# A change to a kernel

A Trainium2 kernel in Tile for eight cores. Each change is traced through the code before it is run; then its result is given, and at the end why.

## The inputs

From the reference program:

~~~python
kernel_name = 'mk_seq_preln_d1_jaxref_r4_5b733f'
~~~

The reference program's inputs, by name, type and shape, before any split over the cores:

~~~text
L0_attn_x: bfloat16 [1, 4096, 256]
L0_attn_w_qkv: bfloat16 [256, 768]
L0_attn_w_out: bfloat16 [256, 256]
L0_ffn_Wg: bfloat16 [8, 256, 256]
L0_ffn_Wu: bfloat16 [8, 256, 256]
L0_ffn_Wd: bfloat16 [8, 256, 256]
L0_ffn_Wr: bfloat16 [256, 8]
L0_ffn_temperature: bfloat16 [1]
~~~

## The kernel

This version passes the check below.

~~~python
import math
import numpy as np
import ml_dtypes
from concourse import bass, mybir
from concourse.libnrt import PhysicalAddress, get_fabric, logical_to_physical_core_id
A = mybir.AluOpType
F = mybir.ActivationFunctionType
X = mybir.AxisListType.X
BF = mybir.dt.bfloat16
F32 = mybir.dt.float32
POOL = mybir.EngineType.Pool
SP = mybir.EngineType.SP
NCORE = 8
TOK = 512
NT = 4
D = 256
H = 16
HD = 16
NE = 8
LOWER = 0.5 - math.log(4.0 / 3.0)
UPPER = 0.5
CENTER = 1.0 / math.e
M = HD + 1
def input_shard_spec():
    return {"L0_attn_x": (None, ("core_a", "core_b", "hbm"), None)}
def _tables():
    half = HD // 2
    inv = (1.0 / 10000.0 ** (np.arange(half, dtype=np.float32) / half)).astype(np.float32)
    fr = np.arange(NCORE * TOK, dtype=np.float32)[:, None] * inv[None, :]
    scale = float(HD ** (-0.25))
    cos = np.cos(fr) * scale
    sin = np.sin(fr) * scale
    cs = np.concatenate([cos, cos, -sin, sin], axis=1)
    cs = cs.reshape(NCORE, NT, 128, 32).transpose(0, 2, 1, 3).reshape(NCORE, 128, NT * 32)
    sel = np.zeros((NCORE, 128, NCORE), np.float32)
    for r in range(NCORE):
        sel[r, :, :r] = 1.0
    percore = np.concatenate([cs, sel], axis=2).astype(ml_dtypes.bfloat16)
    p = np.arange(128)
    ident = np.eye(128)
    caus = (p[:, None] <= p[None, :]) * 1.0
    block = (p[:, None] // HD == np.arange(8 * M)[None, :] // M) * 1.0
    neg = np.where(p[:, None] > p[None, :], -1e30, 0.0)
    cst = np.concatenate([ident, caus, neg, block], axis=1).astype(ml_dtypes.bfloat16)
    par = np.stack([(p // 16) % 2 == 0, (p // 16) % 2 == 1], axis=1)
    tri = np.broadcast_to((np.arange(8)[None, :] < np.arange(8)[:, None]).reshape(1, 64), (128, 64))
    f32c = np.concatenate([par, tri], axis=1).astype(np.float32)
    return percore, cst, f32c
def _zip(*gens):
    gens = [[g, n] for g, n in gens]
    while gens:
        for item in list(gens):
            for _ in range(item[1]):
                try:
                    next(item[0])
                except StopIteration:
                    gens.remove(item)
                    break
def _run(g):
    for _ in g:
        pass
def kernel(tc, ins, outs):
    nc = tc.nc
    V, S, P, T = nc.vector, nc.scalar, nc.gpsimd, nc.tensor
    x_d, out_d = ins["L0_attn_x"], outs[0]
    percore, cst_np, f32_np = _tables()
    t_pc = nc.inline_tensor(percore, name="t_percore")
    t_cst = nc.inline_tensor(cst_np, name="t_cst")
    t_f32 = nc.inline_tensor(f32_np, name="t_f32")
    wsc = nc.dram_tensor("wsc", [2, NE, 256], BF)
    G8 = [list(range(8))]
    with (
        tc.sbuf_pool(name="sb", bufs=1) as sb,
        tc.sbuf_pool(name="wk", bufs=3) as wk,
        tc.psum_pool(name="mm", bufs=4) as mm,
        tc.psum_pool(name="ac", bufs=4) as ac,
    ):
        S.preload_act_table_set("natural_log_exp_and_others")
        xs = sb.tile([128, NT, D], BF, name="xs")
        x_v = x_d[0].rearrange("(c p) d -> p c d", p=128)
        for h in range(2):
            nc.sync.dma_start(out=xs[:, 2 * h : 2 * h + 2], in_=x_v[:, 2 * h : 2 * h + 2])
        cst = sb.tile([128, 3 * 128 + 8 * M], BF, name="cst")
        nc.scalar.dma_start(out=cst[:], in_=t_cst[:, :])
        wqkv = sb.tile([128, 2, 768], BF, name="wqkv")
        nc.scalar.dma_start(out=wqkv[:], in_=ins["L0_attn_w_qkv"].rearrange("(k p) f -> p k f", p=128))
        pid = nc.scalar.partition_id()
        pc = sb.tile([128, NT * 32 + 8], BF, name="pc")
        nc.scalar.dma_start(out=pc[:], in_=t_pc[bass.ds(pid, 1)].rearrange("o p f -> p (o f)"))
        f32c = sb.tile([128, 66], F32, name="f32c")
        nc.sync.dma_start(out=f32c[:], in_=t_f32[:, :])
        wout = sb.tile([128, 2, D], BF, name="wout")
        nc.sync.dma_start(out=wout[:], in_=ins["L0_attn_w_out"].rearrange("(k p) f -> p k f", p=128))
        wr = sb.tile([128, 2, NE], BF, name="wr")
        nc.sync.dma_start(out=wr[:], in_=ins["L0_ffn_Wr"].rearrange("(k p) f -> p k f", p=128))
        tmp_d = ins["L0_ffn_temperature"]
        temp = sb.tile([128, 1], BF, name="temp")
        nc.sync.dma_start(out=temp[:], in_=tmp_d[:].unsqueeze(0).broadcast_to([128, 1]))
        wg = sb.tile([128, NE, 2, 256], BF, name="wg")
        wu = sb.tile([128, NE, 2, 256], BF, name="wu")
        wd = sb.tile([128, NE, 2, 256], BF, name="wd")
        for t, n, s in ((wg, "L0_ffn_Wg", 0), (wu, "L0_ffn_Wu", 0), (wg, "L0_ffn_Wg", 4), (wu, "L0_ffn_Wu", 4)):
            for e in range(s, s + 4, 2):
                nc.sync.dma_start(out=t[:, e : e + 2], in_=ins[n][e : e + 2].rearrange("e (k p) f -> p e k f", p=128))
        for e in range(0, NE, 2):
            nc.sync.dma_start(
                out=wd[:, e : e + 2], in_=ins["L0_ffn_Wd"][e : e + 2].rearrange("e (k p) f -> p e k f", p=128)
            )
        ident = cst[:, 0:128]
        caus = cst[:, 128:256]
        neg = cst[:, 256:384]
        block = cst[:, 384 : 384 + 8 * M]
        par = f32c[:, 0:2]
        tri = f32c[:, 2:66]
        sel = pc[:, NT * 32 : NT * 32 + 8]
        pcv = pc[:, 0 : NT * 32].rearrange("p (c f) -> p c f", f=32)
        wz = sb.tile([128, 512], BF, name="wz")
        V.memset(wz[:], 0.0)
        warm = mm.tile([128, 512], F32, name="warm", tag="mm")
        for _ in range(10):
            T.matmul(warm[:], wz[:, 0:128], wz[:], start=True, stop=True)
        vext = sb.tile([128, NT, H, M], BF, name="vext")
        V.memset(vext[:], 1.0)
        mhalf = sb.tile([128, 2], F32, name="mhalf")
        V.memset(mhalf[:], -0.5)
        eps = sb.tile([128, 1], F32, name="eps")
        V.memset(eps[:], 1e-5)
        xnT = sb.tile([128, 2, TOK], BF, name="xnT")
        kf = sb.tile([128, NT, 256], BF, name="kf")
        qf = sb.tile([128, NT, 256], BF, name="qf")
        qT = sb.tile([128, 2, TOK], BF, name="qT")
        kTm = sb.tile([128, 2, 2, TOK], BF, name="kTm")
        kvl = sb.tile([128, NT, 2, 8 * M], BF, name="kvl")
        tot = sb.tile([128, 2, 8 * M], F32, name="tot")
        cmp_ = sb.tile([128, 2 * M], F32, name="cmp")
        every = sb.tile([128, 8, 2 * M], F32, name="every")
        kvg = sb.tile([128, 2, 8 * M], BF, name="kvg")
        attnT = sb.tile([128, 2, TOK], BF, name="attnT")
        x2 = sb.tile([128, NT, D], F32, name="x2")
        xn2T = sb.tile([128, 2, TOK], BF, name="xn2T")
        lg = sb.tile([128, NT, NE], F32, name="lg")
        hs = sb.tile([128, NE, 2, TOK], BF, name="hs")
        xo = sb.tile([128, NT, D], BF, name="xo")
        wT = sb.tile([NE, 2, 256], BF, name="wT")
        wbc = sb.tile([128, 2, NE, 256], BF, name="wbc")
        gath = sb.tile([128, NT, NCORE, D], BF, name="gath")
        rt_ = sb.tile([128, 1], F32, name="rtmp")
        def hsl(h):
            return slice(h * 256, (h + 1) * 256)
        def csl(c):
            return slice(c * 128, (c + 1) * 128)
        mv1 = sb.tile([128, NT, 2], F32, name="mv1")
        rs1 = sb.tile([128, NT], F32, name="rs1")
        def ln1_stats(c):
            st = wk.tile([128, 6], F32, name="st", bufs=4)
            V.bn_stats(out=st[:], in_=xs[:, c])
            return st
        def ln1_aggr(c, st):
            V.bn_aggr(out=mv1[:, c], in_=st[:])
        def ln1_rstd(h):
            hc = slice(2 * h, 2 * h + 2)
            S.activation(out=rs1[:, hc], in_=mv1[:, hc, 1], func=F.Ln, bias=eps[:])
            S.activation(out=rs1[:, hc], in_=rs1[:, hc], func=F.Exp, scale=-0.5)
        def ln1_norm(c):
            xn = wk.tile([128, D], BF, name="xn", bufs=4)
            V.tensor_scalar(
                out=xn[:], in0=xs[:, c], scalar1=mv1[:, c, 0:1], scalar2=rs1[:, c : c + 1],
                op0=A.subtract, op1=A.mult,
            )
            return xn
        def xt(h, xns):
            tp = mm.tile([128, 2, 2, 128], BF, name="tp", tag="mm")
            for i in range(2):
                for k in range(2):
                    T.transpose(tp[:, k, i], xns[i][:, k * 128 : (k + 1) * 128], ident)
            return tp
        def xt_evac(h, tp, copy):
            copy(out=xnT[:, :, hsl(h)], in_=tp[:].rearrange("p k c t -> p k (c t)"))
        def proj(h, col, name):
            ps = mm.tile([128, 2, 256], F32, name=name, tag="mm")
            for i in range(2):
                for k in range(2):
                    T.matmul(
                        ps[:, i], xnT[:, k, csl(2 * h + i)], wqkv[:, k, col : col + 256],
                        start=(i == 0 and k == 0), stop=k == 1, skip_group_check=True,
                    )
            return ps
        def raw_evac(ps, nm):
            raw = wk.tile([128, 2, 256], BF, name="raw" + nm)
            S.copy(raw[:], ps[:])
            return raw
        def rope_m1(raw, h, nm, eng):
            m1 = wk.tile([128, 2, 256], BF, name="m1" + nm)
            eng.tensor_tensor(
                out=m1[:].rearrange("p c (h j) -> p c h j", j=16),
                in0=raw[:].rearrange("p c (h j) -> p c h j", j=16),
                in1=pcv[:, 2 * h : 2 * h + 2, 0:16].unsqueeze(2).broadcast_to([128, 2, 16, 16]),
                op=A.mult,
            )
            return m1
        def rope_m2(raw, h, nm):
            m2 = wk.tile([128, 2, 256], BF, name="m2" + nm)
            for i in range(2):
                V.tensor_tensor(
                    out=m2[:, i].rearrange("p (h s j) -> p h s j", s=2, j=8),
                    in0=raw[:, i].rearrange("p (h s j) -> p h s j", s=2, j=8)[:, :, ::-1, :],
                    in1=pcv[:, 2 * h + i, 16:32]
                    .rearrange("p (s j) -> p s j", s=2)
                    .unsqueeze(1)
                    .broadcast_to([128, 16, 2, 8]),
                    op=A.mult,
                )
            return m2
        def rope_add(m1, m2, nm):
            xr = wk.tile([128, 2, 256], BF, name="xr" + nm)
            V.tensor_tensor(out=xr[:], in0=m1[:], in1=m2[:], op=A.add)
            return xr
        def rope_exp(xr, nm):
            ex = wk.tile([128, 2, 256], BF, name="ex" + nm)
            S.activation(out=ex[:], in_=xr[:], func=F.Exp)
            return ex
        def elu_p1(xr):
            V.tensor_scalar(out=xr[:], in0=xr[:], scalar1=1.0, scalar2=None, op0=A.add)
        def elu(xr, ex, dst):
            V.tensor_scalar(out=ex[:], in0=ex[:], scalar1=1.0, scalar2=None, op0=A.min)
            V.tensor_tensor(out=dst, in0=xr[:], in1=ex[:], op=A.max)
        def vevac(ps, h):
            S.copy(vext[:, 2 * h : 2 * h + 2, :, 0:16], ps[:].rearrange("p c (h m) -> p c h m", m=16))
        blk2 = block.unsqueeze(1).broadcast_to([128, 2, 8 * M])
        def state(c, kvs, last):
            for hf in range(2):
                T.matmul(
                    kvs[:, hf], kf[:, c, hf * 128 : (hf + 1) * 128],
                    vext[:, c, hf * 8 : hf * 8 + 8].rearrange("p h m -> p (h m)"),
                    start=(c == 0 and hf == 0), stop=c == last, skip_group_check=True,
                )
        def prefix(c, kvs):
            V.tensor_tensor(out=kvl[:, c], in0=kvs[:], in1=blk2, op=A.mult)
        def total(kvs):
            V.tensor_tensor(out=tot[:], in0=kvs[:], in1=blk2, op=A.mult)
            V.tensor_reduce(
                out=cmp_[:].rearrange("p (a m) -> p a m", m=M),
                in_=tot[:].rearrange("p a (h m) -> p a m h", m=M),
                axis=X,
                op=A.add,
            )
        def recv():
            esel = sb.tile([128, 8, 2 * M], F32, name="esel")
            pre = sb.tile([128, 2 * M], F32, name="pre")
            V.tensor_tensor(
                out=esel[:], in0=every[:], in1=sel.unsqueeze(2).broadcast_to([128, 8, 2 * M]), op=A.mult
            )
            V.tensor_reduce(out=pre[:], in_=esel[:].rearrange("p r f -> p f r"), axis=X, op=A.add)
            return V.tensor_tensor(
                out=kvg[:].rearrange("p a (h m) -> p a h m", m=M),
                in0=pre[:].rearrange("p (a m) -> p a m", m=M).unsqueeze(2).broadcast_to([128, 2, 8, M]),
                in1=block.rearrange("p (h m) -> p h m", m=M).unsqueeze(1).broadcast_to([128, 2, 8, M]),
                op=A.mult,
            )
        def tr4(src, h, nm, pool=mm, tag="mm"):
            tp = pool.tile([128, 2, 2, 128], BF, name=nm, tag=tag)
            for k in range(2):
                for i in range(2):
                    T.transpose(tp[:, k, i], src[:, 2 * h + i, k * 128 : (k + 1) * 128], ident)
            return tp[:].rearrange("p k c t -> p k (c t)")
        def kt_evac(h, tp, e):
            S.activation(out=kTm[:, e, :, hsl(h)], in_=tp, func=F.Copy, scale=par[:, e : e + 1])
        def qt_evac(h, tp):
            S.copy(qT[:, :, hsl(h)], tp)
        def smat(c):
            at = wk.tile([128, 4, 4, 128], BF, name="at", bufs=2)
            sps = [mm.tile([128, 4, 128], F32, name="sp", tag="mm") for _ in range(4)]
            n4 = neg.unsqueeze(1).broadcast_to([128, 4, 128])
            for j in range(2):
                T.matmul(sps[j][:], ident, n4, start=True, stop=False, skip_group_check=True)
            for hf in range(2):
                for e in range(2):
                    for j in range(4):
                        pr = slice(32 * j, 32 * j + 32)
                        T.matmul(
                            sps[j][:, hf * 2 + e], kTm[pr, e, hf, csl(c)], qT[pr, hf, csl(c)],
                            start=(j >= 2 and hf == 0 and e == 0), stop=(hf == 1 and e == 1), skip_group_check=True,
                        )
            return at, sps
        def smask(at, sps):
            for j in (2, 3):
                V.tensor_tensor(
                    out=at[:, j], in0=sps[j][:], in1=caus.unsqueeze(1).broadcast_to([128, 4, 128]), op=A.mult
                )
            for j in (0, 1):
                S.activation(out=at[:, j], in_=sps[j][:], func=F.Relu)
        def avmat(c, at):
            av = ac.tile([128, H, M], F32, name="av", tag="ac")
            first = True
            for j in (2, 0, 3, 1):
                for hf in range(2):
                    for e in range(2):
                        h = hf * 8 + j * 2 + e
                        T.matmul(
                            av[:, h], at[:, j, hf * 2 + e], vext[:, c, h],
                            start=first, stop=False, skip_group_check=True,
                        )
                        first = False
            if c:
                inter(c, av, kvl[:, c])
            return av
        def inter(c, av, kv, last=False):
            for hf in range(2):
                T.matmul(
                    av[:, hf * 8 : hf * 8 + 8].rearrange("p h m -> p (h m)"), qT[:, hf, csl(c)], kv[:, hf],
                    start=False, stop=last, skip_group_check=True,
                )
        def norm(c, av):
            dn = wk.tile([128, H], F32, name="dn")
            V.tensor_scalar(out=dn[:], in0=av[:, :, 16], scalar1=1e-6, scalar2=None, op0=A.max)
            V.reciprocal(out=dn[:], in_=dn[:])
            a = wk.tile([128, H, HD], BF, name="attn")
            V.tensor_tensor(
                out=a[:], in0=av[:, :, 0:16], in1=dn[:].unsqueeze(2).broadcast_to([128, H, HD]), op=A.mult
            )
            return a[:].rearrange("p h m -> p (h m)")
        def att_t(c, a):
            tp = mm.tile([128, 2, 128], BF, name="tpa", tag="mm")
            for k in range(2):
                T.transpose(tp[:, k], a[:, k * 128 : (k + 1) * 128], ident)
            S.copy(attnT[:, :, csl(c)], tp[:])
        def oproj(c):
            po = mm.tile([128, D], F32, name="po", tag="mm")
            for hf in range(2):
                T.matmul(po[:], attnT[:, hf, csl(c)], wout[:, hf], start=hf == 0, stop=hf == 1)
            return po
        mv2 = sb.tile([128, NT, 2], F32, name="mv2")
        rs2 = sb.tile([128, NT], F32, name="rs2")
        def resid(c, po):
            V.tensor_tensor(out=x2[:, c], in0=po[:], in1=xs[:, c], op=A.add)
            st = wk.tile([128, 6], F32, name="st2")
            V.bn_stats(out=st[:], in_=x2[:, c])
            V.bn_aggr(out=mv2[:, c], in_=st[:])
            V.tensor_scalar(out=rs2[:, c : c + 1], in0=mv2[:, c, 1:2], scalar1=1e-5, scalar2=None, op0=A.add)
            P.tensor_tensor(out=rs2[:, c : c + 1], in0=rs2[:, c : c + 1], in1=mhalf[:, 0:1], op=A.pow)
        def ln2(c, tp):
            xn2 = wk.tile([128, D], BF, name="xn2")
            V.tensor_scalar(
                out=xn2[:], in0=x2[:, c], scalar1=mv2[:, c, 0:1], scalar2=rs2[:, c : c + 1],
                op0=A.subtract, op1=A.mult,
            )
            for k in range(2):
                T.transpose(tp[:, k, c % 2], xn2[:, k * 128 : (k + 1) * 128], ident)
        def ln2_evac(h, tp):
            S.copy(xn2T[:, :, hsl(h)], tp[:].rearrange("p k c t -> p k (c t)"))
        def logits(h):
            pl = ac.tile([128, 2, NE], F32, name="pl", tag="ac")
            for i in range(2):
                for k in range(2):
                    T.matmul(
                        pl[:, i], xn2T[:, k, csl(2 * h + i)], wr[:, k],
                        start=(i == 0 and k == 0), stop=k == 1, skip_group_check=True,
                    )
            V.tensor_scalar(
                out=lg[:, 2 * h : 2 * h + 2], in0=pl[:], scalar1=rt_[:], scalar2=0.5, op0=A.mult, op1=A.mult
            )
        def gu(h, e):
            g = mm.tile([128, 2, 256], F32, name="g", tag="mm")
            u = mm.tile([128, 2, 256], F32, name="u", tag="mm")
            for t, w in ((g, wg), (u, wu)):
                for i in range(2):
                    for k in range(2):
                        T.matmul(
                            t[:, i], w[:, e, k, i * 128 : (i + 1) * 128], xn2T[:, k, hsl(h)],
                            start=(i == 0 and k == 0), stop=k == 1, skip_group_check=True,
                        )
            sg = wk.tile([128, 2, 256], BF, name="sg")
            S.activation(out=sg[:], in_=g[:], func=F.Silu)
            V.tensor_tensor(out=hs[:, e, :, hsl(h)], in0=u[:], in1=sg[:], op=A.mult)
        def gus(h, es):
            for e in es:
                gu(h, e)
                yield
        def wmul(h, es):
            for e in es:
                V.tensor_tensor(
                    out=hs[:, e, :, hsl(h)], in0=hs[:, e, :, hsl(h)],
                    in1=wbc[:, h, e].unsqueeze(1).broadcast_to([128, 2, 256]), op=A.mult,
                )
                yield
        def rt(name, dt=F32):
            return sb.tile([128, NT, NE], dt, name=name)
        def router():
            inh, d0, d1, w0, zz, fb, th = (rt(n) for n in ("inh", "d0", "d1", "w0", "zz", "fb", "th"))
            t, t2, rk, wb = rt("eta"), rt("etb"), rt("rk"), rt("wb", BF)
            u = sb.tile([128, 2, NT, NE], F32, name="eu")
            pw = sb.tile([128, NT, NE, NE], F32, name="pw")
            pe = sb.tile([128, NT, NE, NE], F32, name="pe")
            s1 = sb.tile([128, NT], F32, name="s1")
            s2 = sb.tile([128, NT], F32, name="s2")
            S.activation(out=th[:], in_=lg[:], func=F.Tanh)
            P.tensor_scalar(out=inh[:], in0=th[:], scalar1=0.5, scalar2=0.5, op0=A.mult, op1=A.add)
            P.tensor_scalar(out=d0[:], in0=inh[:], scalar1=CENTER, scalar2=None, op0=A.subtract)
            yield
            S.activation(out=d1[:], in_=d0[:], func=F.Abs)
            S.activation(out=t[:], in_=d1[:], func=F.Tanh, scale=-5.0)
            S.activation(out=t2[:], in_=d1[:], func=F.Tanh, scale=-0.5 / 0.3)
            P.tensor_scalar(out=u[:, 0], in0=t[:], scalar1=-1.0, scalar2=1.0, op0=A.mult, op1=A.add)
            P.tensor_scalar(out=u[:, 1], in0=t2[:], scalar1=-1.0, scalar2=1.0, op0=A.mult, op1=A.add)
            V.tensor_scalar(out=zz[:], in0=inh[:], scalar1=LOWER, scalar2=None, op0=A.is_ge)
            V.scalar_tensor_tensor(out=zz[:], in0=inh[:], scalar=UPPER, in1=zz[:], op0=A.is_le, op1=A.mult)
            yield
            dj = d1[:].unsqueeze(2).broadcast_to([128, NT, NE, NE])
            de = d1[:].unsqueeze(3).broadcast_to([128, NT, NE, NE])
            trib = tri.rearrange("p (e j) -> p e j", j=8).unsqueeze(1).broadcast_to([128, NT, NE, NE])
            V.tensor_tensor(out=pe[:], in0=dj, in1=de, op=A.is_equal)
            P.tensor_tensor(out=pe[:], in0=pe[:], in1=trib, op=A.mult)
            yield
            V.tensor_tensor(out=pw[:], in0=dj, in1=de, op=A.is_lt)
            P.tensor_tensor(out=pw[:], in0=pw[:], in1=pe[:], op=A.add)
            yield
            V.reciprocal(out=u[:], in_=u[:])
            yield
            V.scalar_tensor_tensor(out=w0[:], in0=t[:], scalar=1.0, in1=u[:, 0], op0=A.add, op1=A.mult)
            V.scalar_tensor_tensor(out=fb[:], in0=t2[:], scalar=1.0, in1=u[:, 1], op0=A.add, op1=A.mult)
            V.tensor_tensor(out=w0[:], in0=w0[:], in1=zz[:], op=A.mult)
            V.tensor_reduce(out=s1[:], in_=w0[:], axis=X, op=A.add)
            yield
            V.tensor_reduce(out=rk[:], in_=pw[:], axis=X, op=A.add)
            V.scalar_tensor_tensor(out=fb[:], in0=rk[:], scalar=1.5, in1=fb[:], op0=A.is_lt, op1=A.mult)
            yield
            V.tensor_scalar(out=s1[:], in0=s1[:], scalar1=1e-8, scalar2=None, op0=A.is_lt)
            P.tensor_tensor(out=fb[:], in0=fb[:], in1=s1[:].unsqueeze(2).broadcast_to([128, NT, NE]), op=A.mult)
            P.tensor_tensor(out=w0[:], in0=w0[:], in1=fb[:], op=A.add)
            yield
            V.tensor_reduce(out=s2[:], in_=w0[:], axis=X, op=A.add)
            V.tensor_scalar(out=s2[:], in0=s2[:], scalar1=1e-8, scalar2=None, op0=A.max)
            V.reciprocal(out=s2[:], in_=s2[:])
            V.tensor_tensor(out=wb[:], in0=w0[:], in1=s2[:].unsqueeze(2).broadcast_to([128, NT, NE]), op=A.mult)
            yield
            tpw = ac.tile([NE, NT, 128], BF, name="tpw", tag="ac")
            for c in range(NT):
                T.transpose(tpw[:, c], wb[:, c], ident)
            S.copy(wT[:], tpw[:].rearrange("e (h c) t -> e h (c t)", h=2))
            for h in range(2):
                nc.sync.dma_start(out=wsc[h], in_=wT[:, h])
            for h in range(2):
                nc.sync.dma_start(out=wbc[:, h], in_=wsc[h].unsqueeze(0).broadcast_to([128, NE, 256]))
            yield
        def down(c, yo):
            y = yo[c // 2][:, c % 2]
            for e in range(NE):
                for i in range(2):
                    T.matmul(
                        y, hs[:, e, i, csl(c)], wd[:, e, i],
                        start=(e == 0 and i == 0 and c % 2 == 0), stop=(e == NE - 1 and i == 1), skip_group_check=True,
                    )
            V.tensor_tensor(out=xo[:, c], in0=y, in1=x2[:, c], op=A.add)
        def send_out(cc, c):
            ov = out_d[0].rearrange("(r c p) d -> p c r d", p=128, c=NT)
            for arm in tc.SwitchCoreId([POOL, SP], n=128):
                r = arm.logical % 8
                if r == 0:
                    nc.sync.dma_start(out=ov[:, c, 0], in_=xo[:, c])
                    cc.wait_inc(cc.sems[1 + c], 7 * 8, acquire=[gath[:, c, 1:8]])
                    nc.sync.dma_start(out=ov[:, c, 1:8], in_=gath[:, c, 1:8])
                else:
                    dst = PhysicalAddress.from_phys(
                        logical_to_physical_core_id(arm.logical - r, arm.node_id_4), node_id=arm.node_id_4
                    )
                    mask = get_fabric().get_dma_mask(arm.pa.rid, int(arm.pa.se_id), dst.rid, int(dst.se_id))
                    engs = [i for i in range(16) if mask >> i & 1][-8:]
                    cc.remote_dma(
                        gath[:, c, r], xo[:, c], remote_sem=cc.sems[1 + c], pid=dst.pnc,
                        routing_id=dst.rid, dma_engine_mask=sum(1 << i for i in engs),
                    )
        def S_copy(out, in_):
            S.copy(out, in_)
        def body(cc):
            st = [ln1_stats(0), ln1_stats(1)]
            ln1_aggr(0, st[0])
            ln1_aggr(1, st[1])
            ln1_rstd(0)
            st += [ln1_stats(2), ln1_stats(3)]
            xn = [ln1_norm(0), ln1_norm(1)]
            ln1_aggr(2, st[2])
            ln1_aggr(3, st[3])
            ln1_rstd(1)
            tpa = xt(0, xn[0:2])
            xt_evac(0, tpa, S_copy)
            V.reciprocal(out=rt_[:], in_=temp[:])
            xn += [ln1_norm(2), ln1_norm(3)]
            tpb = xt(1, xn[2:4])
            xt_evac(1, tpb, V.tensor_copy)
            kp0 = proj(0, 256, "kp")
            rk0 = raw_evac(kp0, "k")
            kp1 = proj(1, 256, "kp")
            vp0 = proj(0, 512, "vp")
            m10, m20 = rope_m1(rk0, 0, "k", V), rope_m2(rk0, 0, "k")
            rk1 = raw_evac(kp1, "k")
            xk0 = rope_add(m10, m20, "k")
            ek0 = rope_exp(xk0, "k")
            qp0 = proj(0, 0, "qp")
            vevac(vp0, 0)
            vp1 = proj(1, 512, "vp")
            elu_p1(xk0)
            m11, m21 = rope_m1(rk1, 1, "k", V), rope_m2(rk1, 1, "k")
            elu(xk0, ek0, kf[:, 0:2])
            xk1 = rope_add(m11, m21, "k")
            ek1 = rope_exp(xk1, "k")
            rq0 = raw_evac(qp0, "q")
            vevac(vp1, 1)
            kvt = ac.tile([128, 2, 8 * M], F32, name="kvt", tag="ac")
            kvs = ac.tile([128, 2, 8 * M], F32, name="kvs", tag="ac")
            qp1 = proj(1, 0, "qp")
            state(0, kvt, 3)
            state(1, kvt, 3)
            state(0, kvs, 2)
            tk0 = tr4(kf, 0, "tpk")
            elu_p1(xk1)
            mq0 = rope_m1(rq0, 0, "q", P)
            rq1 = raw_evac(qp1, "q")
            mq1 = rope_m1(rq1, 1, "q", P)
            nq0 = rope_m2(rq0, 0, "q")
            elu(xk1, ek1, kf[:, 2:4])
            state(2, kvt, 3)
            state(3, kvt, 3)
            kt_evac(0, tk0, 0)
            kt_evac(0, tk0, 1)
            xq0 = rope_add(mq0, nq0, "q")
            eq0 = rope_exp(xq0, "q")
            total(kvt)
            inc = cc.remote_dma_broadcast_einops(every[:], cmp_[:], remote_sem=cc.sems[0], repeat="R p f -> S p R f")
            cc.wait_inc(cc.sems[0], inc, acquire=[every[:]])
            tk1 = tr4(kf, 1, "tpk")
            elu_p1(xq0)
            nq1 = rope_m2(rq1, 1, "q")
            elu(xq0, eq0, qf[:, 0:2])
            tq0 = tr4(qf, 0, "tpq")
            qt_evac(0, tq0)
            xq1 = rope_add(mq1, nq1, "q")
            eq1 = rope_exp(xq1, "q")
            lut = sb.tile([128, 1], BF, name="lut")
            S.activation(out=lut[:], in_=eq1[:, 0, 0:1], func=F.Silu)
            kt_evac(1, tk1, 0)
            kt_evac(1, tk1, 1)
            prefix(1, kvs)
            state(1, kvs, 2)
            elu_p1(xq1)
            prefix(2, kvs)
            state(2, kvs, 2)
            elu(xq1, eq1, qf[:, 2:4])
            s0 = smat(0)
            tq1 = tr4(qf, 1, "tpq", ac, "ac")
            smask(*s0)
            qt_evac(1, tq1)
            prefix(3, kvs)
            s1 = smat(1)
            avs = [avmat(0, s0[0])]
            smask(*s1)
            s2 = smat(2)
            avs.append(avmat(1, s1[0]))
            recv()
            inter(0, avs[0], kvg, True)
            inter(1, avs[1], kvg, True)
            smask(*s2)
            s3 = smat(3)
            a0 = norm(0, avs[0])
            avs.append(avmat(2, s2[0]))
            inter(2, avs[2], kvg, True)
            smask(*s3)
            a1 = norm(1, avs[1])
            att_t(0, a0)
            att_t(1, a1)
            avs.append(avmat(3, s3[0]))
            inter(3, avs[3], kvg, True)
            po0 = oproj(0)
            po1 = oproj(1)
            a2 = norm(2, avs[2])
            resid(0, po0)
            a3 = norm(3, avs[3])
            resid(1, po1)
            att_t(2, a2)
            att_t(3, a3)
            tpA = ac.tile([128, 2, 2, 128], BF, name="tp2", tag="ac")
            ln2(0, tpA)
            po2 = oproj(2)
            po3 = oproj(3)
            resid(2, po2)
            ln2(1, tpA)
            ln2_evac(0, tpA)
            logits(0)
            resid(3, po3)
            gu(0, 0)
            tpB = ac.tile([128, 2, 2, 128], BF, name="tp2", tag="ac")
            ln2(2, tpB)
            ln2(3, tpB)
            ln2_evac(1, tpB)
            logits(1)
            router_steps = router()
            for e in range(1, NE):
                gu(0, e)
                next(router_steps)
            for e in range(0, 5):
                gu(1, e)
                next(router_steps, None)
            _run(router_steps)
            _zip((gus(1, range(5, NE)), 1), (wmul(0, range(NE)), 2))
            yo = [ac.tile([128, 2, D], F32, name=f"yo{i}", tag="ac") for i in range(2)]
            down(0, yo)
            down(1, yo)
            _run(wmul(1, range(NE)))
            down(2, yo)
            down(3, yo)
        with tc.collective(replica_groups=G8, shared_outs=[every[:], gath[:]], sems=1 + NT) as cc:
            with tc.manual_schedule(engines={mybir.EngineType.PE, mybir.EngineType.Activation, mybir.EngineType.DVE}):
                body(cc)
            for c in range(NT):
                send_out(cc, c)
~~~

## The check

Each version is built for the chip and then run in the instruction-level simulator with its race detector on. The run must end, and the outputs must be finite and agree with the reference within bounds. A version can fail by a data race, a semaphore race, a deadlock, NaN or inf, wrong values, a read of memory that it has not written, or a refusal by the build. The simulator fills memory that was never written with NaN and refuses most reads of bytes that still belong to an earlier tile. Tile gives a tile its slot at its first write; tiles of one tag take their slots in the order in which the code first writes them, while other ready work may be reordered; a deadlock over slots is found when the kernel is built. The race detector takes semaphore waits and drains, with what follows from them, as order. Queue order serves between TensorE's matmuls and transposes, except in the row-tile case below; on another engine it does not order a compute instruction's write after an earlier compute instruction's read, whatever the distance. It also counts as data races, when nothing orders them, two engines on one PSUM bank and 32-partition quadrant, reads included; two matmuls from different row tiles of one tiling mode into one bank and quadrant; and two Pool instructions in which different Q7 cores both read or both write the same 16 partitions, the cores being counted from each operand's start partition. A wait on an engine's compute instruction covers its earlier compute instructions. Most reads of SBUF or PSUM bytes last written under another tensor's name are refused, padding included.

## Change 1, to the kernel above

~~~diff
--- before.py
+++ after.py
@@ -75,7 +75,6 @@
         tc.psum_pool(name="mm", bufs=4) as mm,
         tc.psum_pool(name="ac", bufs=4) as ac,
     ):
-        S.preload_act_table_set("natural_log_exp_and_others")
         xs = sb.tile([128, NT, D], BF, name="xs")
         x_v = x_d[0].rearrange("(c p) d -> p c d", p=128)
         for h in range(2):
@@ -84,6 +83,7 @@
         nc.scalar.dma_start(out=cst[:], in_=t_cst[:, :])
         wqkv = sb.tile([128, 2, 768], BF, name="wqkv")
         nc.scalar.dma_start(out=wqkv[:], in_=ins["L0_attn_w_qkv"].rearrange("(k p) f -> p k f", p=128))
+        S.preload_act_table_set("natural_log_exp_and_others")
         pid = nc.scalar.partition_id()
         pc = sb.tile([128, NT * 32 + 8], BF, name="pc")
         nc.scalar.dma_start(out=pc[:], in_=t_pc[bass.ds(pid, 1)].rearrange("o p f -> p (o f)"))
@@ -116,9 +116,9 @@
         pcv = pc[:, 0 : NT * 32].rearrange("p (c f) -> p c f", f=32)
         wz = sb.tile([128, 512], BF, name="wz")
         V.memset(wz[:], 0.0)
-        warm = mm.tile([128, 512], F32, name="warm", tag="mm")
-        for _ in range(10):
-            T.matmul(warm[:], wz[:, 0:128], wz[:], start=True, stop=True)
+        def warmup(bank, n):
+            for _ in range(n):
+                T.matmul(bank, wz[:, 0:128], wz[:], start=True, stop=True, skip_group_check=True)
         vext = sb.tile([128, NT, H, M], BF, name="vext")
         V.memset(vext[:], 1.0)
         mhalf = sb.tile([128, 2], F32, name="mhalf")
@@ -176,8 +176,8 @@
             return tp
         def xt_evac(h, tp, copy):
             copy(out=xnT[:, :, hsl(h)], in_=tp[:].rearrange("p k c t -> p k (c t)"))
-        def proj(h, col, name):
-            ps = mm.tile([128, 2, 256], F32, name=name, tag="mm")
+        def proj(h, col, name, pool=mm, tag="mm"):
+            ps = pool.tile([128, 2, 256], F32, name=name, tag=tag)
             for i in range(2):
                 for k in range(2):
                     T.matmul(
@@ -198,10 +198,10 @@
                 op=A.mult,
             )
             return m1
-        def rope_m2(raw, h, nm):
+        def rope_m2(raw, h, nm, eng):
             m2 = wk.tile([128, 2, 256], BF, name="m2" + nm)
             for i in range(2):
-                V.tensor_tensor(
+                eng.tensor_tensor(
                     out=m2[:, i].rearrange("p (h s j) -> p h s j", s=2, j=8),
                     in0=raw[:, i].rearrange("p (h s j) -> p h s j", s=2, j=8)[:, :, ::-1, :],
                     in1=pcv[:, 2 * h + i, 16:32]
@@ -220,10 +220,12 @@
             S.activation(out=ex[:], in_=xr[:], func=F.Exp)
             return ex
         def elu_p1(xr):
-            V.tensor_scalar(out=xr[:], in0=xr[:], scalar1=1.0, scalar2=None, op0=A.add)
-        def elu(xr, ex, dst):
+            p1 = wk.tile([128, 2, 256], BF, name="p1", bufs=4)
+            V.tensor_scalar(out=p1[:], in0=xr[:], scalar1=1.0, scalar2=None, op0=A.add)
+            return p1
+        def elu(p1, ex, dst):
             V.tensor_scalar(out=ex[:], in0=ex[:], scalar1=1.0, scalar2=None, op0=A.min)
-            V.tensor_tensor(out=dst, in0=xr[:], in1=ex[:], op=A.max)
+            V.tensor_tensor(out=dst, in0=p1[:], in1=ex[:], op=A.max)
         def vevac(ps, h):
             S.copy(vext[:, 2 * h : 2 * h + 2, :, 0:16], ps[:].rearrange("p c (h m) -> p c h m", m=16))
         blk2 = block.unsqueeze(1).broadcast_to([128, 2, 8 * M])
@@ -257,8 +259,9 @@
                 in1=block.rearrange("p (h m) -> p h m", m=M).unsqueeze(1).broadcast_to([128, 2, 8, M]),
                 op=A.mult,
             )
-        def tr4(src, h, nm, pool=mm, tag="mm"):
-            tp = pool.tile([128, 2, 2, 128], BF, name=nm, tag=tag)
+        def tr4(src, h, nm, tp=None):
+            if tp is None:
+                tp = mm.tile([128, 2, 2, 128], BF, name=nm, tag="mm")
             for k in range(2):
                 for i in range(2):
                     T.transpose(tp[:, k, i], src[:, 2 * h + i, k * 128 : (k + 1) * 128], ident)
@@ -289,8 +292,9 @@
                 )
             for j in (0, 1):
                 S.activation(out=at[:, j], in_=sps[j][:], func=F.Relu)
-        def avmat(c, at):
-            av = ac.tile([128, H, M], F32, name="av", tag="ac")
+        def avmat(c, at, av=None):
+            if av is None:
+                av = ac.tile([128, H, M], F32, name="av", tag="ac")
             first = True
             for j in (2, 0, 3, 1):
                 for hf in range(2):
@@ -310,15 +314,22 @@
                     av[:, hf * 8 : hf * 8 + 8].rearrange("p h m -> p (h m)"), qT[:, hf, csl(c)], kv[:, hf],
                     start=False, stop=last, skip_group_check=True,
                 )
-        def norm(c, av):
-            dn = wk.tile([128, H], F32, name="dn")
-            V.tensor_scalar(out=dn[:], in0=av[:, :, 16], scalar1=1e-6, scalar2=None, op0=A.max)
-            V.reciprocal(out=dn[:], in_=dn[:])
-            a = wk.tile([128, H, HD], BF, name="attn")
-            V.tensor_tensor(
-                out=a[:], in0=av[:, :, 0:16], in1=dn[:].unsqueeze(2).broadcast_to([128, H, HD]), op=A.mult
-            )
-            return a[:].rearrange("p h m -> p (h m)")
+        def norm2(cs, avs):
+            dns = []
+            for c in cs:
+                dn = wk.tile([128, H], F32, name="dn")
+                V.tensor_scalar(out=dn[:], in0=avs[c][:, :, 16], scalar1=1e-6, scalar2=None, op0=A.max)
+                dns.append(dn)
+            for dn in dns:
+                V.reciprocal(out=dn[:], in_=dn[:])
+            res = []
+            for c, dn in zip(cs, dns):
+                a = wk.tile([128, H, HD], BF, name="attn")
+                V.tensor_tensor(
+                    out=a[:], in0=avs[c][:, :, 0:16], in1=dn[:].unsqueeze(2).broadcast_to([128, H, HD]), op=A.mult
+                )
+                res.append(a[:].rearrange("p h m -> p (h m)"))
+            return res
         def att_t(c, a):
             tp = mm.tile([128, 2, 128], BF, name="tpa", tag="mm")
             for k in range(2):
@@ -331,13 +342,19 @@
             return po
         mv2 = sb.tile([128, NT, 2], F32, name="mv2")
         rs2 = sb.tile([128, NT], F32, name="rs2")
-        def resid(c, po):
-            V.tensor_tensor(out=x2[:, c], in0=po[:], in1=xs[:, c], op=A.add)
-            st = wk.tile([128, 6], F32, name="st2")
-            V.bn_stats(out=st[:], in_=x2[:, c])
-            V.bn_aggr(out=mv2[:, c], in_=st[:])
-            V.tensor_scalar(out=rs2[:, c : c + 1], in0=mv2[:, c, 1:2], scalar1=1e-5, scalar2=None, op0=A.add)
-            P.tensor_tensor(out=rs2[:, c : c + 1], in0=rs2[:, c : c + 1], in1=mhalf[:, 0:1], op=A.pow)
+        def resid2(cs, pos):
+            sts = []
+            for c, po in zip(cs, pos):
+                V.tensor_tensor(out=x2[:, c], in0=po[:], in1=xs[:, c], op=A.add)
+            for c in cs:
+                st = wk.tile([128, 6], F32, name="st2")
+                V.bn_stats(out=st[:], in_=x2[:, c])
+                sts.append(st)
+            for c, st in zip(cs, sts):
+                V.bn_aggr(out=mv2[:, c], in_=st[:])
+            sl = slice(cs[0], cs[-1] + 1)
+            V.tensor_scalar(out=rs2[:, sl], in0=mv2[:, sl, 1], scalar1=1e-5, scalar2=None, op0=A.add)
+            P.tensor_tensor(out=rs2[:, sl], in0=rs2[:, sl], in1=mhalf[:], op=A.pow)
         def ln2(c, tp):
             xn2 = wk.tile([128, D], BF, name="xn2")
             V.tensor_scalar(
@@ -472,6 +489,8 @@
         def S_copy(out, in_):
             S.copy(out, in_)
         def body(cc):
+            w0 = mm.tile([128, 512], F32, name="warm", tag="mm")
+            warmup(w0[:], 10)
             st = [ln1_stats(0), ln1_stats(1)]
             ln1_aggr(0, st[0])
             ln1_aggr(1, st[1])
@@ -490,115 +509,117 @@
             kp0 = proj(0, 256, "kp")
             rk0 = raw_evac(kp0, "k")
             kp1 = proj(1, 256, "kp")
-            vp0 = proj(0, 512, "vp")
-            m10, m20 = rope_m1(rk0, 0, "k", V), rope_m2(rk0, 0, "k")
+            vp0 = proj(0, 512, "vp", ac, "ac")
+            vp1 = proj(1, 512, "vp", ac, "ac")
+            qp0 = proj(0, 0, "qp")
+            qp1 = proj(1, 0, "qp")
             rk1 = raw_evac(kp1, "k")
+            m10, m20 = rope_m1(rk0, 0, "k", V), rope_m2(rk0, 0, "k", V)
             xk0 = rope_add(m10, m20, "k")
+            pk0 = elu_p1(xk0)
+            vevac(vp0, 0)
             ek0 = rope_exp(xk0, "k")
-            qp0 = proj(0, 0, "qp")
-            vevac(vp0, 0)
-            vp1 = proj(1, 512, "vp")
-            elu_p1(xk0)
-            m11, m21 = rope_m1(rk1, 1, "k", V), rope_m2(rk1, 1, "k")
-            elu(xk0, ek0, kf[:, 0:2])
+            rq0 = raw_evac(qp0, "q")
+            m11, m21 = rope_m1(rk1, 1, "k", V), rope_m2(rk1, 1, "k", V)
+            elu(pk0, ek0, kf[:, 0:2])
             xk1 = rope_add(m11, m21, "k")
+            pk1 = elu_p1(xk1)
             ek1 = rope_exp(xk1, "k")
-            rq0 = raw_evac(qp0, "q")
+            rq1 = raw_evac(qp1, "q")
             vevac(vp1, 1)
+            mq0 = rope_m1(rq0, 0, "q", P)
+            mq1 = rope_m1(rq1, 1, "q", P)
             kvt = ac.tile([128, 2, 8 * M], F32, name="kvt", tag="ac")
             kvs = ac.tile([128, 2, 8 * M], F32, name="kvs", tag="ac")
-            qp1 = proj(1, 0, "qp")
+            tq1 = ac.tile([128, 2, 2, 128], BF, name="tpq1", tag="ac")
+            av0 = ac.tile([128, 512], F32, name="av", tag="ac")
+            warmup(av0[:], 2)
+            state(0, kvs, 2)
             state(0, kvt, 3)
             state(1, kvt, 3)
-            state(0, kvs, 2)
             tk0 = tr4(kf, 0, "tpk")
-            elu_p1(xk1)
-            mq0 = rope_m1(rq0, 0, "q", P)
-            rq1 = raw_evac(qp1, "q")
-            mq1 = rope_m1(rq1, 1, "q", P)
-            nq0 = rope_m2(rq0, 0, "q")
-            elu(xk1, ek1, kf[:, 2:4])
+            warmup(av0[:], 4)
+            nq0 = rope_m2(rq0, 0, "q", V)
+            elu(pk1, ek1, kf[:, 2:4])
+            kt_evac(0, tk0, 0)
+            kt_evac(0, tk0, 1)
             state(2, kvt, 3)
             state(3, kvt, 3)
-            kt_evac(0, tk0, 0)
-            kt_evac(0, tk0, 1)
+            tk1 = tr4(kf, 1, "tpk")
             xq0 = rope_add(mq0, nq0, "q")
+            pq0 = elu_p1(xq0)
             eq0 = rope_exp(xq0, "q")
             total(kvt)
             inc = cc.remote_dma_broadcast_einops(every[:], cmp_[:], remote_sem=cc.sems[0], repeat="R p f -> S p R f")
             cc.wait_inc(cc.sems[0], inc, acquire=[every[:]])
-            tk1 = tr4(kf, 1, "tpk")
-            elu_p1(xq0)
-            nq1 = rope_m2(rq1, 1, "q")
-            elu(xq0, eq0, qf[:, 0:2])
+            nq1 = rope_m2(rq1, 1, "q", V)
+            xq1 = rope_add(mq1, nq1, "q")
+            eq1 = rope_exp(xq1, "q")
+            elu(pq0, eq0, qf[:, 0:2])
+            pq1 = elu_p1(xq1)
+            warmup(av0[:], 4)
             tq0 = tr4(qf, 0, "tpq")
             qt_evac(0, tq0)
-            xq1 = rope_add(mq1, nq1, "q")
-            eq1 = rope_exp(xq1, "q")
-            lut = sb.tile([128, 1], BF, name="lut")
-            S.activation(out=lut[:], in_=eq1[:, 0, 0:1], func=F.Silu)
+            prefix(1, kvs)
+            state(1, kvs, 2)
+            elu(pq1, eq1, qf[:, 2:4])
+            s0 = smat(0)
+            prefix(2, kvs)
+            state(2, kvs, 2)
+            tq1v = tr4(qf, 1, "tpq", tq1)
             kt_evac(1, tk1, 0)
             kt_evac(1, tk1, 1)
-            prefix(1, kvs)
-            state(1, kvs, 2)
-            elu_p1(xq1)
-            prefix(2, kvs)
-            state(2, kvs, 2)
-            elu(xq1, eq1, qf[:, 2:4])
-            s0 = smat(0)
-            tq1 = tr4(qf, 1, "tpq", ac, "ac")
             smask(*s0)
-            qt_evac(1, tq1)
+            qt_evac(1, tq1v)
+            s1 = smat(1)
+            avs = [avmat(0, s0[0], av0[:, 0 : H * M].rearrange("p (h m) -> p h m", m=M))]
+            smask(*s1)
             prefix(3, kvs)
-            s1 = smat(1)
-            avs = [avmat(0, s0[0])]
-            smask(*s1)
             s2 = smat(2)
             avs.append(avmat(1, s1[0]))
             recv()
+            smask(*s2)
             inter(0, avs[0], kvg, True)
             inter(1, avs[1], kvg, True)
-            smask(*s2)
             s3 = smat(3)
-            a0 = norm(0, avs[0])
             avs.append(avmat(2, s2[0]))
             inter(2, avs[2], kvg, True)
+            a0, a1 = norm2((0, 1), avs)
             smask(*s3)
-            a1 = norm(1, avs[1])
+            lut = sb.tile([128, 1], BF, name="lut")
+            S.activation(out=lut[:], in_=s3[0][:, 0, 0, 0:1], func=F.Silu)
             att_t(0, a0)
             att_t(1, a1)
             avs.append(avmat(3, s3[0]))
             inter(3, avs[3], kvg, True)
             po0 = oproj(0)
             po1 = oproj(1)
-            a2 = norm(2, avs[2])
-            resid(0, po0)
-            a3 = norm(3, avs[3])
-            resid(1, po1)
+            a2, a3 = norm2((2, 3), avs)
+            resid2((0, 1), (po0, po1))
             att_t(2, a2)
             att_t(3, a3)
+            po2 = oproj(2)
+            po3 = oproj(3)
             tpA = ac.tile([128, 2, 2, 128], BF, name="tp2", tag="ac")
             ln2(0, tpA)
-            po2 = oproj(2)
-            po3 = oproj(3)
-            resid(2, po2)
             ln2(1, tpA)
             ln2_evac(0, tpA)
+            resid2((2, 3), (po2, po3))
             logits(0)
-            resid(3, po3)
             gu(0, 0)
             tpB = ac.tile([128, 2, 2, 128], BF, name="tp2", tag="ac")
             ln2(2, tpB)
             ln2(3, tpB)
             ln2_evac(1, tpB)
+            gu(0, 1)
             logits(1)
             router_steps = router()
-            for e in range(1, NE):
+            for e in range(2, NE):
+                next(router_steps)
                 gu(0, e)
-                next(router_steps)
             for e in range(0, 5):
+                next(router_steps, None)
                 gu(1, e)
-                next(router_steps, None)
             _run(router_steps)
             _zip((gus(1, range(5, NE)), 1), (wmul(0, range(NE)), 2))
             yo = [ac.tile([128, 2, D], F32, name=f"yo{i}", tag="ac") for i in range(2)]
~~~

### Trace

1. The hunks in order.
   - The table preload moves behind two ACT DMAs.
   - The ten warm matmuls become `warmup(bank, n)`.
   - `proj` and `tr4` take a pool or a ready tile, and `rope_m2` takes an engine.
   - `elu_p1` writes a new tile `p1` (bufs=4) instead of `xr` in place.
   - `avmat` may take a ready view.
   - `norm` and `resid` become `norm2` and `resid2`, over two chunks. `rs2` is handled two columns at a time, with `mhalf[:]`.
   - `body` is reordered: `vp` moves to tag `ac`, and `tq1` and `av0` are named ahead. `smat(0)` moves before `kt_evac(1, …)`, `lut` reads `s3[0]`, and the router steps shift by one.

2. Preload and warm-up. The preload stays ahead of every ACTIVATE in `body`. `w0` is written by ten matmuls from `wz`, which `V.memset` fills, and nothing reads it. Its slot comes free once those matmuls are done, and the router's own `w0` is a separate local. Closed.

3. Tag `mm`, four slots, in order of first write:
   - w0→0, tp→1, tp→2, kp0→3.
   - kp1→0 after the warm matmuls; qp0→1 after `xt_evac(0)`; qp1→2 after `xt_evac(1)`.
   - tk0→3 after `rk0`; tk1→0 after `rk1`; tq0→1 after `rq0`.

   `smat(0)` then needs four slots. They come from qp1 (`rq1`), tk0 (two `kt_evac(0, …)`), tk1 and tq0. Can PE wait for ever on tk1, whose two readers `kt_evac(1, tk1, …)` are now written after `s0 = smat(0)`? ACT's order there is `eq1`, `qt_evac(0, tq0)`, then `kt_evac(1, tk1, 0)` and `kt_evac(1, tk1, 1)`, with `smask(*s0)` only afterwards. `kt_evac(1)` needs tk1, whose transposes precede `smat(0)` on PE, and `par`. `qt_evac(0)` needs tq0, also earlier on PE. `eq1` needs `xq1` from DVE, which needs nq1 and Pool's mq1. Nothing in that chain needs an output of `smat(0)`, so PE stalls for a while and then proceeds.

4. DVE around the same place runs `prefix(1)`, `elu(pq1…)`, `prefix(2)`, `smask(*s0)`. `prefix(1)` needs `state(0, kvs)`. `prefix(2)` needs `state(1, kvs, 2)`, which PE issues before `smat(0)`. PE's `state(2)` comes after `smat(0)` and waits for `prefix(2)`, which does not wait for `smat(0)`. No cycle.

5. Later `mm` trips. `smat(1)` reuses slots that `smask(*s0)` frees; `smat(2)` and `smat(3)` follow `smask` of the previous chunk. After `smask(*s3)` the order is tpa, tpa, po0, po1, tpa, tpa, po2, po3. The third and fourth tpa take slots freed by `S.copy(attnT…)`, and po2 and po3 take those freed by the adds in `resid2((0, 1), …)`, which DVE runs after `norm2((2, 3), avs)`. That `norm2` needs av3, whose matmuls come before `oproj(0)` on PE. Acyclic.

6. Tag `ac`, four slots. First writes:
   - vp0→0, vp1→1, av0→2 (by `warmup(av0[:], 2)`), kvs→3 (`state(0, kvs, 2)` first).
   - kvt→0 after `vevac(vp0, 0)`; tq1→1 after `vevac(vp1, 1)`.
   - av1→0 after `total(kvt)`. av2 and av3 take 1 and 3, freed by `qt_evac(1, tq1v)` and `prefix(3, kvs)`.
   - tpA, pl, tpB and pl take slots freed by the two `norm2` calls. tpw and the two `yo` follow the evacuations.

   Each release precedes the use in code order.

7. Does the warm-up spoil av0? It writes zeros with `start=True` over all 512 columns. `avmat` opens with `start=first` true on its first matmul, which clears the has_written bits of the whole bank over the four quadrants, as the Trainium skill's PSUM page states. The other fifteen heads then overwrite, and `inter(0, avs[0], kvg, True)` adds. No warm-up on `av0` follows `avmat(0)`; the last is `warmup(av0[:], 4)` before tq0. The view holds 16*17 = 272 columns, so `av[:, h]` and `[:, :, 16]` stay inside. Values hold.

8. Data order. `kf[:, 0:2]` and `vext` for chunks 0 and 1 are written before the first `state`, and `kf[:, 2:4]` before `state(2, kvt, 3)` and tk1. `vevac(vp1, 1)` precedes chunk 2. `smat(0)` and `smat(1)` read columns below 256 of kTm and qT, which `kt_evac(0)` and `qt_evac(0)` write. `smat(2)` reads the upper half, after `kt_evac(1)` and `qt_evac(1)`. `kvl[:, 1]` to `kvl[:, 3]` precede the matching `avmat`.

9. `p1`: four calls, four buffers. `rope_exp` and `elu_p1` both only read `xr`, so the order of Exp against the +1 no longer matters. `elu` takes max(p1, min(ex, 1)), the same function. The added space is 4 × 1 KiB per partition.

10. `norm2` uses dn with three buffers and four tiles: the fourth reuses the first after its multiply. The fourth `attn` tile waits for the transposes of `att_t(0, a0)`, which PE issues before `avmat(3)`. `at` has two buffers: `smask(*s2)` waits for `avmat(0)`, which PE issues before `smat(2)`, and `smask(*s3)` waits for `avmat(1)`, before `smat(3)`. No wait turns back on itself.

11. `resid2`: `mv2[:, sl, 1]` is [128, 2], `rs2[:, sl]` [128, 2], `mhalf[:]` [128, 2], filled with -0.5. Pool reads and writes SBUF only, from partition 0, so each Q7 core keeps its own 16 partitions. `st2` has three buffers; its fourth tile follows the first's `bn_aggr`. `lut` reads `s3[0][:, 0, 0, 0:1]`, the `at` tile's j=0 part that ACT's Relu wrote; the Silu output is unused.

12. Router: ten yields. Six plain `next` calls (e=2..7) cannot exhaust it; five with a default follow, the last returning None. `logits(1)` precedes `router()`, so `lg` is complete, and `gu(0, 1)` reads only half 0 of xn2T. The tpw transposes wait on DVE and Pool steps that need no later PE work.

13. Weighing. The riskiest new access is `smat(0)` claiming tk1's slot before that tile's readers appear in the code. It closes because ACT reaches `kt_evac(1, tk1, …)` with no need of `smat(0)`. The remaining risk is a builder that treats that order across engines more strictly; no printed line shows it. The forecast is a pass.

Verdict before the run: it passes the check (chance of passing: 86 in 100).

### Result

The version passed the check.

## Why change 1 passed

A near version deadlocked:

~~~text
concourse.bass_interp.DeadlockException: Deadlock detected!
Tile sp_371 (needed by I-377, InstMatmult from kernel.py::283) is waiting for a slot of tag 'mm' of pool 'mm' (bufs=4); all of that tag's slots are held by sp_368, sp_369, sp_370, tpk_326.
If the tiles on a line above must be live at the same time, raise bufs= for their tag or give some of them another tag.
Core 0, ins I-378, InstMatmult from kernel.py::283 deadlocked waiting for instruction I-377, InstMatmult from kernel.py::283 to start in instruction I-378
Core 0, ins I-379, InstMatmult from kernel.py::283 deadlocked waiting for instruction I-378, InstMatmult from kernel.py::283 to start in instruction I-379
[cut]
~~~

From that version to this one:

~~~diff
--- before.py
+++ after.py
@@ -569,6 +569,6 @@
             tq1v = tr4(qf, 1, "tpq", tq1)
             kt_evac(1, tk1, 0)
+            kt_evac(1, tk1, 1)
             smask(*s0)
-            kt_evac(1, tk1, 1)
             qt_evac(1, tq1v)
             s1 = smat(1)
~~~

The place most likely to break is `s0 = smat(0)`, written before tk1's readers. `smat` takes four slots of tag `mm`, which has `bufs=4`. Its tiles are first written in the order j=0, 1, 2, 3. The slots of qp1, tk0 and tq0 are freed by reads that stand earlier on ACT, so the fourth, `sps[3]`, must have tk1's slot, freed only when both `kt_evac(1, tk1, 0)` and `kt_evac(1, tk1, 1)` have read it.

Here both stand ahead of `smask(*s0)` on ACT, and nothing they need comes from `smat(0)`, so the slot frees and PE goes on.

In the near version `kt_evac(1, tk1, 1)` followed `smask(*s0)`. That function's Relu needs `sps[0]` and `sps[1]` finished, and their last matmuls (hf=1, e=1) come after the first write of `sps[3]` on PE. PE waited for the slot, ACT for PE, and the read that frees the slot stood behind ACT's Relu.

The message fits: sp_371 waits for a slot of tag `mm`, held by sp_368, sp_369, sp_370 and tpk_326. That last is tk1: the only other tile named `tpk` is tk0, and both of its readers, `kt_evac(0, tk0, 0)` and `kt_evac(0, tk0, 1)`, stand earlier on ACT and need nothing from `smat(0)`. The slot rule comes from the message and the statement of the check. ACT's order follows from the code, whose `tc.manual_schedule` names PE, Activation and DVE; the Trainium skill also calls ACT's queue strict FIFO.

On a chip. No chip run of this version is shown, and a pass in the simulator leaves that open.

The trace in hindsight. The forecast was right, and for the real cause. Step 3 decided it: it put tk1 among the four slots of `smat(0)`, listed ACT's order with `smask(*s0)` after both `kt_evac(1, …)` calls, and found no need of `smat(0)` in that chain.

Recounted: 272 columns for the view, ten yields against six plain and five defaulted `next` calls, four `p1` tiles of 1 KiB per partition.

Step 13's doubt, a "builder that treats that order across engines more strictly", rested on a guess and is settled by the pass. The trace did not note that moving one `kt_evac` past `smask(*s0)` would close the cycle.

To carry over. When a change moves a group that claims every slot of a tag ahead of another tile's readers, check that all those readers stand, on their own engine, before the first instruction that needs the group's results.
